# A change to a kernel

A Trainium2 kernel in Tile. Each change is traced through the code before it is run; then its result is given, and at the end why.

## The inputs

From the reference program:

~~~python
kernel_name = 'mk_cond_seq_d2_seqx_r4_4bc551'
~~~

The reference program's inputs, by name, type and shape:

~~~text
x: float32 [2, 1024, 288]
cond_1152: float32 [2, 288]
L0_cond_W_qkv: float32 [288, 864]
L0_cond_b_qkv: float32 [864]
L0_cond_W_proj: float32 [288, 288]
L0_cond_b_proj: float32 [288]
L0_cond_W_fc1: float32 [288, 1152]
L0_cond_b_fc1: float32 [1152]
L0_cond_W_fc2: float32 [1152, 288]
L0_cond_b_fc2: float32 [288]
L0_cond_W_ada: float32 [288, 1728]
L0_cond_b_ada: float32 [1728]
L1_cond_qkv_w: float32 [288, 864]
L1_cond_qkv_b: float32 [864]
L1_cond_proj_w: float32 [288, 288]
L1_cond_proj_b: float32 [288]
L1_cond_fc1_w: float32 [288, 1152]
L1_cond_fc1_b: float32 [1152]
L1_cond_fc2_w: float32 [1152, 288]
L1_cond_fc2_b: float32 [288]
L1_cond_ada_w: float32 [288, 1728]
L1_cond_ada_b: float32 [1728]
~~~

## The kernel

This version passes the check below. Parts that the changes do not touch are left out, as marked.

~~~python
from contextlib import ExitStack
import concourse.bass as bass
import concourse.tile as tile
from concourse import mybir
from concourse.masks import make_identity
from concourse._compat import with_exitstack
F32 = mybir.dt.float32
F32R = mybir.dt.float32r
BF16 = mybir.dt.bfloat16
I32 = mybir.dt.int32
AF = mybir.ActivationFunctionType
ALU = mybir.AluOpType
AX = mybir.AxisListType
B, T, C = 2, 1024, 288
H, D = 16, 18
FF = 1152
NT = T // 128
NF = FF // 128
EPS = 1e-6
SCALE = float(D) ** -0.5
SLOT = 2688
NSLOT = 8
VW = 320
PASSES = [
# ... lines 25 to 34 left out
class Gen:
    def __init__(self, g):
        self.g, self.done, self.value = g, False, None
    def step(self):
        if not self.done:
            try:
                next(self.g)
            except StopIteration as e:
                self.done, self.value = True, e.value
@with_exitstack
def tile_dit2(ctx: ExitStack, tc: tile.TileContext, x, cond, *rest):
# ... lines 46 to 48 left out
    W = [dict(zip(names, rest[10 * l : 10 * l + 10])) for l in range(2)]
    const = ctx.enter_context(tc.tile_pool(name="const", bufs=1))
    slots = ctx.enter_context(tc.tile_pool(name="slots", bufs=NSLOT))
    work = ctx.enter_context(tc.tile_pool(name="work", bufs=2))
    psum = ctx.enter_context(tc.tile_pool(name="psum", bufs=2, space=bass.MemoryType.PSUM))
    dram = ctx.enter_context(tc.tile_pool(name="dram", bufs=1, space=bass.MemoryType.DRAM))
    def slot(shape, dt, name):
        return slots.tile(shape, dt, tag="slot", name=name)
    def ps_s(name):
        return psum.tile([128, 1024], F32, tag="S", name=name)
    def ps_t(name):
        return psum.tile([128, 512], F32, tag="T", name=name)
    def ps_m(name):
        return psum.tile([128, 512], F32, tag="M", name=name)
    def stg(shape, dt, name):
        return work.tile(shape, dt, tag="stg", name=name, bufs=5)
    def t288(name):
        return work.tile([128, C], F32, tag="t288", name=name, bufs=3)
    def dma(out, in_):
        if out.dtype == F32R:
            out = out.bitcast(F32)
        if in_.dtype == F32R:
            in_ = in_.bitcast(F32)
        nc.sync.dma_start(out=out, in_=in_)
    ident = const.tile([128, 128], F32, name="ident")
    make_identity(nc, ident)
    pbuf = const.tile([128, 2, 4, 512], F32, name="pbuf")
    qbuf = const.tile([128, 4, T], F32R, name="qbuf")
    kbuf = const.tile([128, 4, 2, T], F32R, name="kbuf")
    pflat = pbuf.rearrange("p a b c -> p (a b c)")
    qflat = qbuf.rearrange("p a t -> p (a t)")
    negones = const.tile([128, 128], F32R, name="negones")
    nc.vector.memset(negones.bitcast(F32), -1.0)
    ones = slot([1, T], F32, "ones")
    nc.vector.memset(ones, 1.0)
    nc.vector.memset(kbuf.bitcast(F32), 0.0)
# ... lines 85 to 87 left out
    od = [dram.tile([T, C], F32, name=f"od{b}") for b in range(B)]
    xs = [dram.tile([T, C], F32, name=f"xs{b}") for b in range(B)]
    csil = const.tile([97, 3, B], F32, name="csil")
    adad = [dram.tile([B, 6, C], F32, name=f"adad{l}") for l in range(2)]
    def prep_cond():
        c6 = work.tile([6, 96], F32, name="c6")
        dma(out=c6, in_=cond.rearrange("b (k p) -> (b k) p", p=96))
        pc = ps_m("pc")
        nc.tensor.transpose(pc[:96, :6], c6, ident[:6, :6])
        ce = work.tile([96, 6], F32, name="ce")
        nc.scalar.activation(ce, pc[:96, :6], AF.Exp, scale=-1.0)
        cd = work.tile([96, 6], F32, name="cd")
        nc.vector.tensor_scalar(cd, ce, 1.0, None, ALU.add)
        cr = work.tile([96, 6], F32, name="cr")
# ... lines 102 to 108 left out
        )
    def ada_rows(l, c0, n):
        wa = slot([97, 3, n * C], F32, f"wa{l}{c0}")
        cols = slice(c0 * C, (c0 + n) * C)
        dma(out=wa[:96], in_=W[l]["W_ada"][:, cols].rearrange("(k p) n -> p k n", p=96))
        dma(out=wa[96:97, 2, :], in_=W[l]["b_ada"][cols].unsqueeze(0))
        row = slot([B, n, C], F32, f"adarow{l}{c0}")
        for i in range(n):
            comp = c0 + i
            pa = ps_m(f"pa{l}{comp}")
            for k in range(3):
                kr = 97 if k == 2 else 96
                nc.tensor.matmul(
                    pa[:B, :C],
                    csil[:kr, k, :],
                    wa[:kr, k, i * C : (i + 1) * C],
                    start=(k == 0),
                    stop=(k == 2),
                )
            nc.vector.tensor_scalar(
                row[:, i, :], pa[:B, :C], 1.0 if comp % 3 == 1 else 0.0, None, ALU.add
            )
        dma(out=adad[l][:, c0 : c0 + n, :], in_=row)
    def ada_load(l, which, b):
        ad = work.tile([128, 3, C], F32, tag="ada", name=f"ada{l}{which}{b}", bufs=4)
        dma(
            out=ad.rearrange("p c n -> p (c n)"),
            in_=adad[l][b, 3 * which : 3 * which + 3, :]
            .rearrange("c n -> (c n)")
            .partition_broadcast(128),
        )
        return ad
    def copy(eng, out, in_):
        if eng == "a":
            nc.scalar.copy(out, in_)
        elif eng == "v":
            nc.vector.tensor_copy(out, in_)
        else:
            nc.gpsimd.tensor_copy(out, in_)
    def sub(eng, out, a, b):
        (nc.vector if eng == "v" else nc.gpsimd).tensor_tensor(out, a, b, ALU.subtract)
    def load_stack(w, c0, n, name, eng="gg", raw=None, wt=None):
        if raw is None:
            raw = slot([128, 5, n], F32, name + "r")
        for dst, r0, k, s0 in (
            (0, 0, 128, 0),
            (1, 0, 128, 128),
            (2, 0, 32, 256),
            (2, 32, 96, 0),
            (3, 0, 128, 96),
# ... lines 159 to 169 left out
    def load_fc2(w, name, eng="gg"):
        raw = slot([128, NF, C], F32, name + "r")
        dma(out=raw, in_=w.rearrange("(k p) n -> p k n", p=128))
        wh = slot([128, NF, C], F32R, name + "h")
        wl = slot([128, NF, C], F32R, name + "l")
        copy(eng[0], wh, raw)
        sub(eng[1], wl, raw, wh.bitcast(F32))
        return wh, wl
    def bcast_bias(v, c0, name):
        t = work.tile([128, C], F32, tag="bias", name=name, bufs=2)
        dma(out=t, in_=v[c0 : c0 + C].partition_broadcast(128))
        return t
    def ln_stats(xt, mv, name):
        st = work.tile([128, 6], F32, tag="st", name="st" + name)
        nc.vector.bn_stats(st, xt)
        nc.vector.bn_aggr(mv, st)
    def ln_rstd(mv, n, name):
        v = work.tile([128, n], F32, tag=f"v{n}", name="v" + name)
        nc.vector.tensor_scalar(v, mv[:, :, 1], EPS, None, ALU.add)
        y = work.tile([128, n], F32, tag=f"y{n}", name="y" + name)
        nc.vector.tensor_scalar(y.bitcast(I32), v.bitcast(I32), 1, None, ALU.arith_shift_right)
        nc.vector.tensor_scalar(
            y.bitcast(I32), y.bitcast(I32), -1, 0x5F3759DF, ALU.mult, ALU.add
        )
        nc.vector.tensor_scalar(v, v, -0.5, None, ALU.mult)
        for i in range(3):
            a = work.tile([128, n], F32, tag=f"a{n}", name=f"a{i}" + name)
            nc.vector.tensor_tensor(a, y, y, ALU.mult)
            nc.vector.tensor_tensor(a, a, v, ALU.mult)
            nc.vector.scalar_tensor_tensor(y, a, 1.5, y, ALU.add, ALU.mult)
        return y
    def ln_apply(xt, mean, rs, sc1, sh, name):
        t = t288("lt" + name)
        nc.vector.scalar_tensor_tensor(t, xt, mean, sc1, ALU.subtract, ALU.mult)
        h = t288("lh" + name)
        nc.vector.scalar_tensor_tensor(h, t, rs, sh, ALU.mult, ALU.add)
        return h
    def split_transpose(src, dst, name, ev):
        sp = work.tile([128, 640], F32R, tag="sp", name="sp" + name)
        spf = sp.bitcast(F32)
        nc.scalar.copy(sp[:, 0:C], src)
        nc.vector.tensor_tensor(sp[:, C : 2 * C], src, spf[:, 0:C], ALU.subtract)
        nc.gpsimd.tensor_copy(sp[:, 576:640], spf[:, 224:288])
        pt = ps_s("pt" + name)
        for i in range(5):
            nc.tensor.transpose(pt[:, 128 * i : 128 * (i + 1)], spf[:, 128 * i : 128 * (i + 1)], ident)
        pv = pt[:, 0:640].rearrange("p (k t) -> p k t", t=128)
        if len(dst.shape) == 4:
            pv = pv.rearrange("p k (i r) -> p k i r", r=16)
        if ev == "a":
            nc.scalar.copy(dst, pv)
        else:
            nc.vector.tensor_copy(dst, pv)
    def phase_q(l, b, L):
        src = x[b] if l == 0 else xs[b]
        hT = [slot([128, 5, 512], F32R, f"hT{l}{b}{i}") for i in range(2)]
        V = slot([128, NT, VW], F32, f"V{l}{b}")
        nc.gpsimd.memset(V, 1.0)
        L.V[b] = V
        qks = dram.tile([32, 2, D, T], F32R, name=f"qks{l}{b}")
        L.qks[b] = qks
        for i in range(NT):
            nm = f"q{l}{b}{i}"
            if i % 4 == 0:
                mv = work.tile([128, 4, 2], F32, tag="mv4", name=f"mv{l}{b}{i}")
                xq = []
                for j in range(4):
                    xt = work.tile([128, C], F32, tag="xt", name=f"xt{nm}{j}", bufs=5)
                    dma(out=xt, in_=src[(i + j) * 128 : (i + j + 1) * 128, :])
                    ln_stats(xt, mv[:, j, :], f"{nm}{j}")
                    xq.append(xt)
                rs = ln_rstd(mv, 4, nm)
            j = i % 4
            h = ln_apply(
                xq[j], mv[:, j, 0:1], rs[:, j : j + 1], L.msa[b][:, 1, :], L.msa[b][:, 0, :], nm
            )
            split_transpose(h, hT[i // 4][:, :, (i % 4) * 128 : (i % 4) * 128 + 128], nm, "va"[i % 2])
            yield
        for half in range(2):
# ... lines 249 to 290 left out
    LEAD = 11
    def phase_a(l, L):
        nblk = B * 8
        pairs = {}
        mx = {}
        acc = {}
        P = {}
# ... lines 298 to 310 left out
        def blk(n):
            return n // 8, (n % 8) // 2, n % 2
        later = []
        def s_tile(s, e):
            n, i = divmod(s, 8)
            b, g, half = blk(n)
            if i == 0 and e == 0:
                mx[n] = work.tile([128, 16], F32, tag="mx", name=f"mx{l}{n}", bufs=3)
            qt, pp = divmod(i, 2)
            qst, kt = pairs[(b, 2 * g + pp)]
            tl = ps_s(f"S{l}{s}{e}")
            q0 = half * 512 + qt * 128
            for c in range(2):
                nc.tensor.matmul(
                    tl[:, 512 * c : 512 * c + 512],
                    qst[0:108, q0 : q0 + 128],
                    kt[0:108, e, 512 * c : 512 * c + 512],
                    start=True,
                    stop=True,
                )
            col = 4 * (2 * pp + e) + qt
            nc.vector.tensor_reduce(mx[n][:, col : col + 1], tl, AX.X, ALU.max)
            if i == 7 and e == 1:
                later.append(lambda: max_rows(n))
        def max_rows(n):
            b, g, half = blk(n)
            pm = ps_m(f"pm{l}{n}")
            nc.tensor.transpose(pm[:16, :128], mx[n], ident)
            mr = work.tile([16, 128], F32R, tag="mr", name=f"mr{l}{n}")
            nc.vector.tensor_scalar(mr, pm[:16, :128], -1.0, None, ALU.mult)
            for i in range(2):
                dma(
                    out=pairs[(b, 2 * g + i)][0][108:110, half * 512 : half * 512 + 512],
                    in_=mr[8 * i : 8 * i + 8, :],
                )
        def st_pair(s, pp):
            n, kt_i = divmod(s, 8)
            b, g, half = blk(n)
            p = P[s] = pbuf[:, s % 2]
            qst, kt = pairs[(b, 2 * g + pp)]
            for e in range(2):
                tl = ps_t(f"T{l}{s}{pp}{e}")
                nc.tensor.matmul(
                    tl,
                    kt[0:110, e, kt_i * 128 : kt_i * 128 + 128],
                    qst[0:110, half * 512 : half * 512 + 512],
                    start=True,
                    stop=True,
                )
                nc.scalar.activation(p[:, 2 * pp + e, :], tl, AF.Exp, scale=SCALE)
        def av_step(s):
            n, kt_i = divmod(s, 8)
            b, g, half = blk(n)
            if kt_i == 0:
                acc[n] = ps_m(f"av{l}{n}")
            p = P.pop(s)
            for j in range(4):
                h = 4 * g + j
                nc.tensor.matmul(
                    acc[n][32 * j : 32 * j + 32, :],
                    L.V[b][:, kt_i, 19 * h : 19 * h + 32],
                    p[:, j, :],
                    start=(kt_i == 0),
                    stop=(kt_i == 7),
                )
            if kt_i == 7:
                ot = stg([128, 512], F32, f"ot{l}{n}")
                nc.scalar.copy(ot, acc.pop(n))
                later.append(lambda: finish(n, ot))
        def finish(n, ot):
            b, g, half = blk(n)
            po = ps_m(f"po{l}{n}")
            for q in range(4):
                nc.tensor.transpose(
                    po[:, 128 * q : 128 * q + 128], ot[:, 128 * q : 128 * q + 128], ident
                )
            pv = po.rearrange("p (q j d) -> p q j d", q=4, j=4)
            rd = work.tile([128, 4, 4], F32, tag="rd", name=f"rd{l}{n}")
            nc.vector.reciprocal(rd, pv[:, :, :, D])
            on = work.tile([128, 4, 72], F32, tag="on", name=f"on{l}{n}", bufs=1)
            nc.vector.tensor_tensor(
                on.rearrange("p q (j d) -> p q j d", d=D),
                pv[:, :, :, 0:D],
                rd.unsqueeze(3).to_broadcast([128, 4, 4, D]),
                ALU.mult,
            )
            dma(
                out=od[b][512 * half : 512 * half + 512, 72 * g : 72 * g + 72].rearrange(
                    "(q p) c -> p q c", p=128
                ),
                in_=on,
            )
        nsteps = nblk * 8
        for t in range(-LEAD, nsteps + 1):
# ... lines 405 to 413 left out
            todo, later = later, []
            if 0 <= t < nsteps:
                st_pair(t, 0)
            if 0 < t:
                av_step(t - 1)
            if 0 <= t < nsteps:
                st_pair(t, 1)
            for f in todo:
                f()
            if s < nsteps:
                s_tile(s, 0)
                s_tile(s, 1)
            yield t
        for f in later:
            f()
    def gate_bias(l, b, L):
        g1 = work.tile([128, C], F32, tag="gb1", name=f"gb1{l}{b}", bufs=1)
        nc.gpsimd.tensor_tensor(g1, L.msa[b][:, 2, :], L.bp, ALU.mult)
        g2 = work.tile([128, C], F32, tag="gb2", name=f"gb2{l}{b}", bufs=1)
        nc.gpsimd.tensor_tensor(g2, L.mlp[b][:, 2, :], L.b2, ALU.mult)
        L.gb[b] = (g1, g2)
    def mlp_front(l, b, L, q, rows, osrc):
        if q == 0:
            gate_bias(l, b, L)
        h2 = qflat[:, 1280 * (q % 2) : 1280 * (q % 2) + 1280].rearrange("p (k t) -> p k t", k=5)
        mv = work.tile([128, 2, 2], F32, tag="mv2", name=f"mv2{l}{b}{q}")
        x2 = []
        for i in range(2):
            nm = f"p{l}{b}{q}{i}"
            xt = work.tile([128, C], F32, tag="xt", name="xt" + nm, bufs=5)
            dma(out=xt, in_=rows[i])
            nc.gpsimd.tensor_tensor(xt, xt, L.gb[b][0], ALU.add)
            x2.append(work.tile([128, C], F32, tag="x2", name="x2" + nm, bufs=4))
            oT = work.tile([128, 5, 128], F32R, tag="oT", name="oT" + nm)
            split_transpose(osrc(i), oT, "o" + nm, "v")
            pp = ps_m("pp" + nm)
            for n, (xa, wa, kr) in enumerate(PASSES):
                nc.tensor.matmul(
                    pp[:, :C], oT[:kr, xa, :], L.wp[:kr, wa, :], start=(n == 0), stop=(n == 6)
                )
            t = t288("pt" + nm)
            nc.vector.tensor_tensor(t, pp[:, :C], L.msa[b][:, 2, :], ALU.mult)
            nc.vector.tensor_tensor(x2[i], t, xt, ALU.add)
            ln_stats(x2[i], mv[:, i, :], nm)
            yield
        rs = ln_rstd(mv, 2, f"p{l}{b}{q}")
        for i in range(2):
            nm = f"p{l}{b}{q}{i}"
            h = ln_apply(
                x2[i], mv[:, i, 0:1], rs[:, i : i + 1], L.mlp[b][:, 1, :], L.mlp[b][:, 0, :], nm
            )
            split_transpose(h, h2[:, :, i * 128 : i * 128 + 128], "h" + nm, "a")
            nc.gpsimd.tensor_tensor(x2[i], x2[i], L.gb[b][1], ALU.add)
            yield
        return h2, x2
    def mlp_back(l, b, L, q, h2, x2, dst):
        gelu = AF.Gelu_apprx_tanh if l == 0 else AF.Gelu
        gh = slot([128, NF, 256], F32R, f"gh{l}{b}{q}")
        gl = slot([128, NF, 256], F32R, f"gl{l}{b}{q}")
        for m in range(NF):
            pf = ps_t(f"pf{l}{b}{q}{m}")
            wt = L.w1[m // 3]
            mo = (m % 3) * 128
            for n, (xa, wa, kr) in enumerate(PASSES):
                nc.tensor.matmul(
                    pf[:, :256],
                    wt[:kr, wa, mo : mo + 128],
                    h2[:kr, xa, :],
                    start=(n == 0),
                    stop=(n == 6),
                )
            g = stg([128, 256], F32, f"g{l}{b}{q}{m}")
            bias = L.b1[:, m : m + 1]
            nc.scalar.activation(g, pf[:, :256], gelu, bias=bias)
            nc.scalar.activation(gh[:, m, :], pf[:, :256], gelu, bias=bias)
            nc.vector.tensor_tensor(gl[:, m, :], g, gh[:, m, :].bitcast(F32), ALU.subtract)
            yield
        for i in range(2):
            po = ps_m(f"pz{l}{b}{q}{i}")
            c = slice(i * 128, i * 128 + 128)
            for k in range(NF):
                for n, (g, w) in enumerate(((gh, L.w2h), (gh, L.w2l), (gl, L.w2h))):
                    nc.tensor.matmul(
                        po[:, :C],
                        g[:, k, c],
                        w[:, k, :],
                        start=(k == 0 and n == 0),
                        stop=(k == NF - 1 and n == 2),
                    )
            t = t288(f"zt{l}{b}{q}{i}")
            nc.vector.tensor_tensor(t, po[:, :C], L.mlp[b][:, 2, :], ALU.mult)
            y = t288(f"y{l}{b}{q}{i}")
            nc.vector.tensor_tensor(y, t, x2[i], ALU.add)
            dma(out=dst[i], in_=y)
            yield
    def rows0(t, b, q):
        return [t[b][(2 * q + i) * 128 : (2 * q + i + 1) * 128, :] for i in range(2)]
    def front0(b, q, L):
        def osrc(i):
            ox = work.tile([128, C], F32, tag="ox", name=f"ox{b}{q}{i}")
            dma(out=ox, in_=rows0(od, b, q)[i])
            return ox
        return mlp_front(0, b, L, q, rows0(x, b, q), osrc)
    QPARTS = (0, 1, 0, 1, 0, 2)
    KPARTS = (0, 0, 1, 1, 2, 0)
    def make_masks():
        mq = slot([8, 16 * 256], BF16, "mq")
        m1 = slot([8, 8, 32], F32, "m1")
        nc.vector.tensor_copy(m1, ident[:8, :8].unsqueeze(2).to_broadcast([8, 8, 32]))
        nc.vector.tensor_copy(
            mq.rearrange("p (h n) -> p h n", h=16),
            m1.rearrange("p i r -> p (i r)").unsqueeze(1).to_broadcast([8, 16, 256]),
        )
        mk = slot([8, 16 * 256], BF16, "mk")
        nc.vector.tensor_scalar(mk, mq, -1.0, 1e30, ALU.add, ALU.mult)
        md = dram.tile([2, 8, 16 * 256], BF16, name="md")
        dma(out=md[0], in_=mq)
        dma(out=md[1], in_=mk)
        return md
    def phase_q1(b, qtr, L):
        hT = qflat[:, 2560:3840].rearrange("p (k t) -> p k t", k=5)
        for i in range(2):
            nm = f"r{b}{qtr}{i}"
            xt = work.tile([128, C], F32, tag="xt", name="xt" + nm, bufs=5)
            t0 = qtr * 256 + i * 128
            dma(out=xt, in_=xs[b][t0 : t0 + 128, :])
            mv = work.tile([128, 1, 2], F32, tag="mv1", name="mv" + nm)
            ln_stats(xt, mv[:, 0, :], nm)
            rs = ln_rstd(mv, 1, nm)
            h = ln_apply(xt, mv[:, 0, 0:1], rs, L.msa[b][:, 1, :], L.msa[b][:, 0, :], nm)
            dst = hT.rearrange("p k (i o r) -> p o k i r", i=8, o=2)[:, i]
            split_transpose(h, dst, nm, "va"[i % 2])
            yield
        qkd = dram.tile([32, 3, D, 256], BF16, name=f"qkd{b}{qtr}")
        vd = L.vd[b]
        L.qkd[b, qtr] = qkd
        for mt in range(7):
            mm = min(126, 3 * C - mt * 126)
            wt, wo = L.wqkv[mt // 2], (mt % 2) * 126
            pq = ps_m(f"pq{b}{qtr}{mt}")
            for n, (xa, wa, kr) in enumerate(PASSES):
                nc.tensor.matmul(
# ... lines 556 to 581 left out
    kturn = [0]
    def kview(dt):
        i = kturn[0] % 2
        kturn[0] += 1
        t = kbuf[:, 2 * i : 2 * i + 2].rearrange("p a e t -> p (a e t)")
        return t.bitcast(dt)
    def phase_v1(b, L):
        vt = kview(F32).rearrange("p (h n) -> p h n", h=16)
        nc.gpsimd.memset(vt, 1.0)
        for c in range(4):
            dma(
                out=vt[32 * c : 32 * c + 18],
                in_=L.vd[b][:, :, 256 * c : 256 * c + 256].rearrange("h d n -> d h n"),
            )
        vf = vt.rearrange("p h (i r) -> p (h i) r", r=32)
        L.V = pbuf.rearrange("p o b c -> p o (b c)").rearrange("p o (r c d) -> p o r c d", r=16, c=4)
        for r in range(0, 32, 4):
            pv = ps_m(f"pv{b}{r}")
            for i in range(4):
                nc.tensor.transpose(pv[:, 128 * i : 128 * i + 128], vf[:, :, r + i], ident)
            dst = L.V[:, r // 16, r % 16 : r % 16 + 4].rearrange("p r c d -> p (r c d)")
            if r % 8:
                nc.scalar.copy(dst, pv)
            else:
                nc.vector.tensor_copy(dst, pv)
            yield
    def phase_a1(b, qtr, L, md):
        qkd = L.qkd[b, qtr]
        nm = f"{b}{qtr}"
        kv = kview(BF16).rearrange("p (w h n) -> p w h n", w=2, h=16)
        st = []
        for w, parts in enumerate((QPARTS, KPARTS)):
            t = kv[:, w]
            for k, part in enumerate(parts):
                dma(
                    out=t[18 * k : 18 * k + 18],
                    in_=qkd[16 * w : 16 * w + 16, part].rearrange("h d n -> d h n"),
                )
            dma(out=t[108:116].rearrange("p h n -> p (h n)"), in_=md[w])
            st.append(t.rearrange("p h (i r) -> p (h i) r", r=32))
        qs, ks = st
        yield
        res = []
        for o in range(2):
            on = f"{nm}{o}"
            def grp(t, j, m):
                return t[0:116, :, 16 * o + 4 * m + j]
            mx = work.tile([128, 2, 8], F32, tag="mx1", name="mx" + on)
            for half in range(2):
                ps = ps_s(f"s{half}" + on)
                for i in range(8):
                    m, j = divmod(half * 8 + i, 4)
                    nc.tensor.matmul(
                        ps[:, 128 * i : 128 * i + 128], grp(qs, j, m), grp(ks, j, m), start=True, stop=True
                    )
                nc.vector.tensor_reduce(
                    mx[:, half, :], ps.rearrange("p (g n) -> p g n", n=128), AX.X, ALU.max
                )
            yield
            av = ps_m("av" + on)
            for m in range(4):
                dg = stg([128, 4, 128], F32R, f"dg{m}" + on)
                for j in range(4):
                    i = 4 * m + j
                    nc.vector.tensor_scalar(
                        dg[:, j, :], ident, mx[:, i // 8, i % 8 : i % 8 + 1], None, ALU.mult
                    )
                pt = ps_t(f"t{m}" + on)
                nc.tensor.matmul(pt, negones, dg.rearrange("p j n -> p (j n)"), start=True, stop=False)
                for j in range(4):
                    nc.tensor.matmul(
                        pt[:, 128 * j : 128 * j + 128],
                        grp(ks, j, m),
                        grp(qs, j, m),
                        start=False,
                        stop=(j == 3),
                    )
                P = stg([128, 512], F32, f"P{m}" + on)
                nc.scalar.activation(P, pt, AF.Exp, scale=SCALE)
                for j in range(4):
                    nc.tensor.matmul(
                        av[32 * j : 32 * j + 32, 128 * m : 128 * m + 128],
                        L.V[:, o, 4 * m + j, qtr, :],
                        P[:, 128 * j : 128 * j + 128],
                        start=True,
                        stop=True,
                    )
                yield
            ot = stg([128, 512], F32, "ot" + on)
            nc.scalar.copy(ot, av)
            po = ps_m("po" + on)
            for m in range(4):
                nc.tensor.transpose(
                    po[:, 128 * m : 128 * m + 128], ot[:, 128 * m : 128 * m + 128], ident
                )
            pj = po.rearrange("p (g d) -> p g d", d=32)
            rd = work.tile([128, 16], F32, tag="rd1", name="rd" + on)
            nc.vector.reciprocal(rd, pj[:, :, D])
            ox = work.tile([128, C], F32, tag="ox", name="ox" + on)
            nc.vector.tensor_tensor(
                ox.rearrange("p (g d) -> p g d", d=D),
                pj[:, :, 0:D],
                rd.unsqueeze(2).to_broadcast([128, 16, D]),
                ALU.mult,
            )
            res.append(ox)
            yield
        return res
    def rows1(t, b, qtr):
        v = t[b].rearrange("(h r) c -> h r c", r=64)
        return [v[:, 8 * g : 8 * g + 8, :] for g in (2 * qtr, 2 * qtr + 1)]
    def load_q_weights(l, L):
        w = W[l]
        L.wqk0 = load_stack(w["W_qkv"], 0, 378, f"wqk0{l}", "av")
        L.wqk1 = load_stack(w["W_qkv"], 378, 198, f"wqk1{l}", "av")
        L.wv = load_stack(w["W_qkv"], 576, 288, f"wv{l}", "ag")
        L.bqk = work.tile([128, 5], F32, tag="bqk", name=f"bqk{l}", bufs=1)
        dma(
            out=L.bqk[:126, 0:4], in_=w["b_qkv"][0:504].rearrange("(m p) -> p m", p=126)
        )
        dma(out=L.bqk[:72, 4:5], in_=w["b_qkv"][504:576].unsqueeze(1))
        L.bv = bcast_bias(w["b_qkv"], 2 * C, "bv")
    def load_q_weights1(L):
        w = W[1]
        L.wqkv = []
        for i in range(4):
            n = min(252, 864 - 252 * i)
            raw = pflat[:, 1280 * (i % 3) : 1280 * (i % 3) + 5 * n].rearrange("p (k n) -> p k n", k=5)
            wt = kbuf[:, i].rearrange("p e t -> p (e t)")[:, : 7 * n].rearrange("p (k n) -> p k n", k=7)
            L.wqkv.append(load_stack(w["W_qkv"], 252 * i, n, f"wqkv{i}", "ag", raw, wt))
        L.bqkv = work.tile([128, 7], F32, tag="bqkv", name="bqkv", bufs=1)
        dma(out=L.bqkv[:126, 0:6], in_=w["b_qkv"][0:756].rearrange("(m p) -> p m", p=126))
        dma(out=L.bqkv[:108, 6:7], in_=w["b_qkv"][756:864].unsqueeze(1))
    def load_p_weights(l, L, eng):
        w = W[l]
        L.wp = load_stack(w["W_proj"], 0, C, f"wp{l}", eng)
        L.bp = bcast_bias(w["b_proj"], 0, "bp")
        yield
        L.w1 = []
        for i in range(3):
            L.w1.append(load_stack(w["W_fc1"], 384 * i, 384, f"w1{l}{i}", eng))
            yield
        L.w2h, L.w2l = load_fc2(w["W_fc2"], f"w2{l}", eng)
        L.b1 = work.tile([128, NF], F32, tag="b1", name=f"b1{l}", bufs=1)
        dma(out=L.b1, in_=w["b_fc1"].rearrange("(m p) -> p m", p=128))
        L.b2 = bcast_bias(w["b_fc2"], 0, "b2")
    def drain(g):
        while True:
            try:
                next(g)
            except StopIteration as e:
                return e.value
    def weave(*gens):
        gens = [(g if isinstance(g, Gen) else Gen(g), n) for g, n in gens]
        while not all(g.done for g, _ in gens):
            for g, n in gens:
                for _ in range(n):
                    g.step()
        return [g.value for g, _ in gens]
    prep_cond()
    L = L0 = Block()
    L.V, L.qks, L.gb = [None] * B, [None] * B, [None] * B
    ada_rows(0, 0, 3)
    load_q_weights(0, L)
    L.msa = [ada_load(0, 0, b) for b in range(B)]
    drain(phase_q(0, 0, L))
    ada_rows(0, 3, 3)
    L.mlp = [ada_load(0, 1, b) for b in range(B)]
    A = phase_a(0, L)
    order = tc.manual_schedule(engines={mybir.EngineType.PE})
    order.__enter__()
    Q = phase_q(0, 1, L)
    for i in range(LEAD):
        next(A)
        for _ in range(3):
            next(Q, None)
    drain(Q)
    pw = load_p_weights(0, L, "gg")
    fr = Gen(front0(0, 0, L))
    for t in A:
        if t in (66, 74, 82, 98, 106):
            next(pw, None)
        if t == 10:
            ada_rows(1, 0, 3)
            ada_rows(1, 3, 3)
        if t == 12:
            md = make_masks()
        if t >= 118:
            fr.step()
    order.__exit__(None, None, None)
    P0 = [(b, q) for b in range(B) for q in range(4)]
    L = L1 = Block()
    L.gb = [None] * B
    L.qkd = {}
    L.vd = [dram.tile([16, D, T], F32, name=f"vd{b}") for b in range(B)]
    (cur,) = weave((fr, 1))
    for i, (b, q) in enumerate(P0):
        back = mlp_back(0, b, L0, q, *cur, rows0(xs, b, q))
        fr = front0(*P0[i + 1], L0) if i + 1 < len(P0) else iter(())
        if b == 1:
            if q == 0:
                load_q_weights1(L1)
                L1.msa = [ada_load(1, 0, b) for b in range(B)]
            _, cur, _ = weave((back, 1), (fr, 1), (phase_q1(0, q, L1), 1))
        else:
            _, cur = weave((back, 1), (fr, 1))
    pw = load_p_weights(1, L, "ag")
    for qtr in range(4):
        weave((phase_q1(1, qtr, L), 1), (pw, 1))
    drain(pw)
    L.mlp = [ada_load(1, 1, b) for b in range(B)]
    drain(phase_v1(0, L))
    ox = drain(phase_a1(0, 0, L, md))
    for i, (b, q) in enumerate(P0):
        fr = mlp_front(1, b, L, q, rows1(xs, b, q), lambda i: ox[i])
        if i + 1 < len(P0):
            nb, nq = P0[i + 1]
            if nq == 0:
                drain(phase_v1(nb, L))
            cur, nox = weave((fr, 1), (phase_a1(nb, nq, L, md), 2))
        else:
            cur = drain(fr)
            nox = None
        drain(mlp_back(1, b, L, q, *cur, rows1(out, b, q)))
        ox = nox
_INS = [
    "x",
    "cond_1152",
# ... lines 810 to 830 left out
_OUTS = [((2, 1024, 288), "float32")]
def kernel(**inputs):
# ... lines 833 to 839 left out
    for name in _INS:
        a = _np.ascontiguousarray(inputs[name])
        arrays[f"in_{name}_dram"] = a
        args.append(nc.dram_tensor(f"in_{name}_dram", a.shape, _mybir.dt.from_np(a.dtype), kind="ExternalInput").ap())
    for i, (shape, dtype) in enumerate(_OUTS):
        dt = _mybir.dt.from_np(_np.dtype(dtype))
        args.append(nc.dram_tensor(f"out_{i}_dram", shape, dt, kind="ExternalOutput").ap())
# ... lines 847 to 852 left out
~~~

## The check

Each version is built for the chip and then run in the instruction-level simulator with its race detector on. The run must end, and the outputs must be finite and agree with the reference within bounds. A version can fail by a data race, a semaphore race, a deadlock, NaN or inf, wrong values, a read of memory that it has not written, or a refusal by the build. The simulator fills memory that was never written with NaN and refuses most reads of bytes that still belong to an earlier tile. Tile gives a tile its slot at its first write; tiles of one tag take their slots in the order in which the code first writes them, while other ready work may be reordered; a deadlock over slots is found when the kernel is built. The race detector takes semaphore waits and drains, with what follows from them, as order. Queue order serves between TensorE's matmuls and transposes, except in the row-tile case below; on another engine it does not order a compute instruction's write after an earlier compute instruction's read, whatever the distance. It also counts as data races, when nothing orders them, two engines on one PSUM bank and 32-partition quadrant, reads included; two matmuls from different row tiles of one tiling mode into one bank and quadrant; and two Pool instructions in which different Q7 cores both read or both write the same 16 partitions, the cores being counted from each operand's start partition. A wait on an engine's compute instruction covers its earlier compute instructions. Most reads of SBUF or PSUM bytes last written under another tensor's name are refused, padding included.

## Change 1, to the kernel above

~~~diff
--- before.py
+++ after.py
@@ -61,7 +61,7 @@
     def ps_m(name):
         return psum.tile([128, 512], F32, tag="M", name=name)
     def stg(shape, dt, name):
-        return work.tile(shape, dt, tag="stg", name=name, bufs=5)
+        return work.tile(shape, dt, tag="stg", name=name, bufs=4)
     def t288(name):
         return work.tile([128, C], F32, tag="t288", name=name, bufs=3)
     def dma(out, in_):
@@ -77,8 +77,6 @@
     kbuf = const.tile([128, 4, 2, T], F32R, name="kbuf")
     pflat = pbuf.rearrange("p a b c -> p (a b c)")
     qflat = qbuf.rearrange("p a t -> p (a t)")
-    negones = const.tile([128, 128], F32R, name="negones")
-    nc.vector.memset(negones.bitcast(F32), -1.0)
     ones = slot([1, T], F32, "ones")
     nc.vector.memset(ones, 1.0)
     nc.vector.memset(kbuf.bitcast(F32), 0.0)
@@ -204,22 +202,23 @@
         h = t288("lh" + name)
         nc.vector.scalar_tensor_tensor(h, t, rs, sh, ALU.mult, ALU.add)
         return h
-    def split_transpose(src, dst, name, ev):
-        sp = work.tile([128, 640], F32R, tag="sp", name="sp" + name)
+    def split(src, name):
+        sp = work.tile([128, 640], F32R, tag="sp", name="sp" + name, bufs=4)
         spf = sp.bitcast(F32)
         nc.scalar.copy(sp[:, 0:C], src)
         nc.vector.tensor_tensor(sp[:, C : 2 * C], src, spf[:, 0:C], ALU.subtract)
         nc.gpsimd.tensor_copy(sp[:, 576:640], spf[:, 224:288])
+        return spf
+    def transpose(spf, dst, name, ev):
         pt = ps_s("pt" + name)
         for i in range(5):
             nc.tensor.transpose(pt[:, 128 * i : 128 * (i + 1)], spf[:, 128 * i : 128 * (i + 1)], ident)
         pv = pt[:, 0:640].rearrange("p (k t) -> p k t", t=128)
         if len(dst.shape) == 4:
             pv = pv.rearrange("p k (i r) -> p k i r", r=16)
-        if ev == "a":
-            nc.scalar.copy(dst, pv)
-        else:
-            nc.vector.tensor_copy(dst, pv)
+        copy(ev, dst, pv)
+    def split_transpose(src, dst, name, ev):
+        transpose(split(src, name), dst, name, ev)
     def phase_q(l, b, L):
         src = x[b] if l == 0 else xs[b]
         hT = [slot([128, 5, 512], F32R, f"hT{l}{b}{i}") for i in range(2)]
@@ -234,7 +233,7 @@
                 mv = work.tile([128, 4, 2], F32, tag="mv4", name=f"mv{l}{b}{i}")
                 xq = []
                 for j in range(4):
-                    xt = work.tile([128, C], F32, tag="xt", name=f"xt{nm}{j}", bufs=5)
+                    xt = work.tile([128, C], F32, tag="xt", name=f"xt{nm}{j}", bufs=4)
                     dma(out=xt, in_=src[(i + j) * 128 : (i + j + 1) * 128, :])
                     ln_stats(xt, mv[:, j, :], f"{nm}{j}")
                     xq.append(xt)
@@ -387,7 +386,8 @@
             pv = po.rearrange("p (q j d) -> p q j d", q=4, j=4)
             rd = work.tile([128, 4, 4], F32, tag="rd", name=f"rd{l}{n}")
             nc.vector.reciprocal(rd, pv[:, :, :, D])
-            on = work.tile([128, 4, 72], F32, tag="on", name=f"on{l}{n}", bufs=1)
+            on = work.tile([128, C], F32, tag="ox", name=f"on{l}{n}")
+            on = on.rearrange("p (q c) -> p q c", q=4)
             nc.vector.tensor_tensor(
                 on.rearrange("p q (j d) -> p q j d", d=D),
                 pv[:, :, :, 0:D],
@@ -414,15 +414,15 @@
             todo, later = later, []
             if 0 <= t < nsteps:
                 st_pair(t, 0)
-            if 0 < t:
-                av_step(t - 1)
-            if 0 <= t < nsteps:
-                st_pair(t, 1)
             for f in todo:
                 f()
             if s < nsteps:
                 s_tile(s, 0)
                 s_tile(s, 1)
+            if 0 <= t < nsteps:
+                st_pair(t, 1)
+            if 0 < t:
+                av_step(t - 1)
             yield t
         for f in later:
             f()
@@ -437,34 +437,45 @@
             gate_bias(l, b, L)
         h2 = qflat[:, 1280 * (q % 2) : 1280 * (q % 2) + 1280].rearrange("p (k t) -> p k t", k=5)
         mv = work.tile([128, 2, 2], F32, tag="mv2", name=f"mv2{l}{b}{q}")
-        x2 = []
-        for i in range(2):
-            nm = f"p{l}{b}{q}{i}"
-            xt = work.tile([128, C], F32, tag="xt", name="xt" + nm, bufs=5)
+        x2, xin, so, sh = [], [], [], []
+        nms = [f"p{l}{b}{q}{i}" for i in range(2)]
+        for i, nm in enumerate(nms):
+            xt = work.tile([128, C], F32, tag="xt", name="xt" + nm, bufs=4)
             dma(out=xt, in_=rows[i])
             nc.gpsimd.tensor_tensor(xt, xt, L.gb[b][0], ALU.add)
+            xin.append(xt)
             x2.append(work.tile([128, C], F32, tag="x2", name="x2" + nm, bufs=4))
-            oT = work.tile([128, 5, 128], F32R, tag="oT", name="oT" + nm)
-            split_transpose(osrc(i), oT, "o" + nm, "v")
+            so.append(split(osrc(i), "o" + nm))
+        yield
+        oT = []
+        for i, nm in enumerate(nms):
+            oT.append(work.tile([128, 5, 128], F32R, tag="oT", name="oT" + nm))
+            transpose(so[i], oT[i], "o" + nm, "v")
+            yield
+        for i, nm in enumerate(nms):
             pp = ps_m("pp" + nm)
             for n, (xa, wa, kr) in enumerate(PASSES):
                 nc.tensor.matmul(
-                    pp[:, :C], oT[:kr, xa, :], L.wp[:kr, wa, :], start=(n == 0), stop=(n == 6)
+                    pp[:, :C], oT[i][:kr, xa, :], L.wp[:kr, wa, :], start=(n == 0), stop=(n == 6)
                 )
             t = t288("pt" + nm)
             nc.vector.tensor_tensor(t, pp[:, :C], L.msa[b][:, 2, :], ALU.mult)
-            nc.vector.tensor_tensor(x2[i], t, xt, ALU.add)
+            nc.vector.tensor_tensor(x2[i], t, xin[i], ALU.add)
             ln_stats(x2[i], mv[:, i, :], nm)
-            yield
+            if i == 0:
+                yield
         rs = ln_rstd(mv, 2, f"p{l}{b}{q}")
-        for i in range(2):
-            nm = f"p{l}{b}{q}{i}"
+        for i, nm in enumerate(nms):
             h = ln_apply(
                 x2[i], mv[:, i, 0:1], rs[:, i : i + 1], L.mlp[b][:, 1, :], L.mlp[b][:, 0, :], nm
             )
-            split_transpose(h, h2[:, :, i * 128 : i * 128 + 128], "h" + nm, "a")
+            sh.append(split(h, "h" + nm))
             nc.gpsimd.tensor_tensor(x2[i], x2[i], L.gb[b][1], ALU.add)
-            yield
+        yield
+        for i, nm in enumerate(nms):
+            transpose(sh[i], h2[:, :, i * 128 : i * 128 + 128], "h" + nm, "a")
+            if i == 0:
+                yield
         return h2, x2
     def mlp_back(l, b, L, q, h2, x2, dst):
         gelu = AF.Gelu_apprx_tanh if l == 0 else AF.Gelu
@@ -488,24 +499,23 @@
             nc.scalar.activation(gh[:, m, :], pf[:, :256], gelu, bias=bias)
             nc.vector.tensor_tensor(gl[:, m, :], g, gh[:, m, :].bitcast(F32), ALU.subtract)
             yield
+        pz = ps_s(f"pz{l}{b}{q}")
+        terms = [(k, g, w) for k in range(NF) for g, w in ((gh, L.w2h), (gh, L.w2l), (gl, L.w2h))]
         for i in range(2):
-            po = ps_m(f"pz{l}{b}{q}{i}")
-            c = slice(i * 128, i * 128 + 128)
-            for k in range(NF):
-                for n, (g, w) in enumerate(((gh, L.w2h), (gh, L.w2l), (gl, L.w2h))):
-                    nc.tensor.matmul(
-                        po[:, :C],
-                        g[:, k, c],
-                        w[:, k, :],
-                        start=(k == 0 and n == 0),
-                        stop=(k == NF - 1 and n == 2),
-                    )
+            po = pz[:, 512 * i : 512 * i + C]
+            for n, (k, g, w) in enumerate(terms):
+                nc.tensor.matmul(
+                    po, g[:, k, i * 128 : i * 128 + 128], w[:, k, :], start=(n == 0), stop=(n == 26)
+                )
+                if n % 9 == 8 and n < 26:
+                    yield
             t = t288(f"zt{l}{b}{q}{i}")
-            nc.vector.tensor_tensor(t, po[:, :C], L.mlp[b][:, 2, :], ALU.mult)
+            nc.vector.tensor_tensor(t, po, L.mlp[b][:, 2, :], ALU.mult)
             y = t288(f"y{l}{b}{q}{i}")
             nc.vector.tensor_tensor(y, t, x2[i], ALU.add)
             dma(out=dst[i], in_=y)
-            yield
+            if i == 0:
+                yield
     def rows0(t, b, q):
         return [t[b][(2 * q + i) * 128 : (2 * q + i + 1) * 128, :] for i in range(2)]
     def front0(b, q, L):
@@ -524,26 +534,31 @@
             mq.rearrange("p (h n) -> p h n", h=16),
             m1.rearrange("p i r -> p (i r)").unsqueeze(1).to_broadcast([8, 16, 256]),
         )
-        mk = slot([8, 16 * 256], BF16, "mk")
-        nc.vector.tensor_scalar(mk, mq, -1.0, 1e30, ALU.add, ALU.mult)
-        md = dram.tile([2, 8, 16 * 256], BF16, name="md")
+        mk = slot([10, 16 * 256], BF16, "mk")
+        nc.vector.memset(mk, 1.0)
+        nc.vector.tensor_scalar(mk[:8], mq, -1.0, 1e30, ALU.add, ALU.mult)
+        md = [dram.tile([n, 16 * 256], BF16, name=f"md{n}") for n in (8, 10)]
         dma(out=md[0], in_=mq)
         dma(out=md[1], in_=mk)
         return md
     def phase_q1(b, qtr, L):
         hT = qflat[:, 2560:3840].rearrange("p (k t) -> p k t", k=5)
+        sp = []
         for i in range(2):
             nm = f"r{b}{qtr}{i}"
-            xt = work.tile([128, C], F32, tag="xt", name="xt" + nm, bufs=5)
+            xt = work.tile([128, C], F32, tag="xt", name="xt" + nm, bufs=4)
             t0 = qtr * 256 + i * 128
             dma(out=xt, in_=xs[b][t0 : t0 + 128, :])
             mv = work.tile([128, 1, 2], F32, tag="mv1", name="mv" + nm)
             ln_stats(xt, mv[:, 0, :], nm)
             rs = ln_rstd(mv, 1, nm)
             h = ln_apply(xt, mv[:, 0, 0:1], rs, L.msa[b][:, 1, :], L.msa[b][:, 0, :], nm)
+            sp.append(split(h, nm))
+        yield
+        for i in range(2):
             dst = hT.rearrange("p k (i o r) -> p o k i r", i=8, o=2)[:, i]
-            split_transpose(h, dst, nm, "va"[i % 2])
-            yield
+            transpose(sp[i], dst, f"r{b}{qtr}{i}", "va"[i])
+        yield
         qkd = dram.tile([32, 3, D, 256], BF16, name=f"qkd{b}{qtr}")
         vd = L.vd[b]
         L.qkd[b, qtr] = qkd
@@ -617,62 +632,61 @@
                     out=t[18 * k : 18 * k + 18],
                     in_=qkd[16 * w : 16 * w + 16, part].rearrange("h d n -> d h n"),
                 )
-            dma(out=t[108:116].rearrange("p h n -> p (h n)"), in_=md[w])
+            dma(out=t[108 : 116 + 2 * w].rearrange("p h n -> p (h n)"), in_=md[w])
             st.append(t.rearrange("p h (i r) -> p (h i) r", r=32))
         qs, ks = st
         yield
-        res = []
+        mrow = []
         for o in range(2):
             on = f"{nm}{o}"
-            def grp(t, j, m):
-                return t[0:116, :, 16 * o + 4 * m + j]
-            mx = work.tile([128, 2, 8], F32, tag="mx1", name="mx" + on)
+            mx = work.tile([128, 16], F32, tag="mx1", name="mx" + on)
             for half in range(2):
                 ps = ps_s(f"s{half}" + on)
                 for i in range(8):
-                    m, j = divmod(half * 8 + i, 4)
+                    r = 16 * o + 8 * half + i
                     nc.tensor.matmul(
-                        ps[:, 128 * i : 128 * i + 128], grp(qs, j, m), grp(ks, j, m), start=True, stop=True
-                    )
-                nc.vector.tensor_reduce(
-                    mx[:, half, :], ps.rearrange("p (g n) -> p g n", n=128), AX.X, ALU.max
-                )
-            yield
-            av = ps_m("av" + on)
-            for m in range(4):
-                dg = stg([128, 4, 128], F32R, f"dg{m}" + on)
-                for j in range(4):
-                    i = 4 * m + j
-                    nc.vector.tensor_scalar(
-                        dg[:, j, :], ident, mx[:, i // 8, i % 8 : i % 8 + 1], None, ALU.mult
-                    )
-                pt = ps_t(f"t{m}" + on)
-                nc.tensor.matmul(pt, negones, dg.rearrange("p j n -> p (j n)"), start=True, stop=False)
-                for j in range(4):
-                    nc.tensor.matmul(
-                        pt[:, 128 * j : 128 * j + 128],
-                        grp(ks, j, m),
-                        grp(qs, j, m),
-                        start=False,
-                        stop=(j == 3),
-                    )
-                P = stg([128, 512], F32, f"P{m}" + on)
-                nc.scalar.activation(P, pt, AF.Exp, scale=SCALE)
-                for j in range(4):
-                    nc.tensor.matmul(
-                        av[32 * j : 32 * j + 32, 128 * m : 128 * m + 128],
-                        L.V[:, o, 4 * m + j, qtr, :],
-                        P[:, 128 * j : 128 * j + 128],
+                        ps[:, 128 * i : 128 * i + 128],
+                        qs[0:116, :, r],
+                        ks[0:116, :, r],
                         start=True,
                         stop=True,
                     )
+                nc.vector.tensor_reduce(
+                    mx[:, 8 * half : 8 * half + 8], ps.rearrange("p (g n) -> p g n", n=128), AX.X, ALU.max
+                )
+                if half:
+                    mh = work.tile([128, 2, 16], BF16, tag="mh", name="mh" + on)
+                    nc.vector.tensor_scalar(mh[:, 0, :], mx, -1.0, None, ALU.mult)
+                    nc.vector.scalar_tensor_tensor(
+                        mh[:, 1, :], mx, -1.0, mh[:, 0, :], ALU.mult, ALU.subtract
+                    )
+                    for k in range(2):
+                        dma(out=qs[116 + k : 117 + k, :, 16 * o : 16 * o + 16], in_=mh[:, k, :])
                 yield
-            ot = stg([128, 512], F32, "ot" + on)
-            nc.scalar.copy(ot, av)
+        av = [None, None]
+        P = {}
+        res = []
+        def av_step(o, m):
+            if m == 0:
+                av[o] = ps_m(f"av{nm}{o}")
+            for j in range(4):
+                nc.tensor.matmul(
+                    av[o][32 * j : 32 * j + 32, 128 * m : 128 * m + 128],
+                    L.V[:, o, 4 * m + j, qtr, :],
+                    P[o, m][:, 128 * j : 128 * j + 128],
+                    start=True,
+                    stop=True,
+                )
+            if m == 3:
+                ot = stg([128, 512], F32, f"ot{nm}{o}")
+                nc.scalar.copy(ot, av[o])
+                av[o] = ot
+        def finish(o):
+            on = f"{nm}{o}"
             po = ps_m("po" + on)
             for m in range(4):
                 nc.tensor.transpose(
-                    po[:, 128 * m : 128 * m + 128], ot[:, 128 * m : 128 * m + 128], ident
+                    po[:, 128 * m : 128 * m + 128], av[o][:, 128 * m : 128 * m + 128], ident
                 )
             pj = po.rearrange("p (g d) -> p g d", d=32)
             rd = work.tile([128, 16], F32, tag="rd1", name="rd" + on)
@@ -685,7 +699,28 @@
                 ALU.mult,
             )
             res.append(ox)
+        units = [(o, m) for o in range(2) for m in range(4)]
+        for n, (o, m) in enumerate(units):
+            pt = ps_t(f"t{nm}{o}{m}")
+            for j in range(4):
+                r = 16 * o + 4 * m + j
+                nc.tensor.matmul(
+                    pt[:, 128 * j : 128 * j + 128],
+                    ks[0:118, :, r],
+                    qs[0:118, :, r],
+                    start=True,
+                    stop=True,
+                )
+            P[o, m] = stg([128, 512], F32, f"P{nm}{o}{m}")
+            nc.scalar.activation(P[o, m], pt, AF.Exp, scale=SCALE)
+            if n:
+                av_step(*units[n - 1])
+            if n == 6:
+                finish(0)
             yield
+        av_step(1, 3)
+        yield
+        finish(1)
         return res
     def rows1(t, b, qtr):
         v = t[b].rearrange("(h r) c -> h r c", r=64)
@@ -748,7 +783,8 @@
     ada_rows(0, 3, 3)
     L.mlp = [ada_load(0, 1, b) for b in range(B)]
     A = phase_a(0, L)
-    order = tc.manual_schedule(engines={mybir.EngineType.PE})
+    PE, ACT = mybir.EngineType.PE, mybir.EngineType.Activation
+    order = tc.manual_schedule(engines={PE})
     order.__enter__()
     Q = phase_q(0, 1, L)
     for i in range(LEAD):
@@ -757,6 +793,7 @@
             next(Q, None)
     drain(Q)
     pw = load_p_weights(0, L, "gg")
+    P0 = [(b, q) for b in range(B) for q in range(4)]
     fr = Gen(front0(0, 0, L))
     for t in A:
         if t in (66, 74, 82, 98, 106):
@@ -766,44 +803,62 @@
             ada_rows(1, 3, 3)
         if t == 12:
             md = make_masks()
-        if t >= 118:
+        if t >= 120:
             fr.step()
     order.__exit__(None, None, None)
-    P0 = [(b, q) for b in range(B) for q in range(4)]
+    order = tc.manual_schedule(engines={PE, ACT})
+    order.__enter__()
+    def run(pattern, **gens):
+        for c in pattern.replace(" ", ""):
+            if gens[c] is not None:
+                gens[c].step()
+        for c, g in gens.items():
+            while c != "A" and g is not None and not g.done:
+                g.step()
     L = L1 = Block()
     L.gb = [None] * B
     L.qkd = {}
     L.vd = [dram.tile([16, D, T], F32, name=f"vd{b}") for b in range(B)]
-    (cur,) = weave((fr, 1))
+    load_q_weights1(L1)
+    run("", F=fr)
     for i, (b, q) in enumerate(P0):
-        back = mlp_back(0, b, L0, q, *cur, rows0(xs, b, q))
-        fr = front0(*P0[i + 1], L0) if i + 1 < len(P0) else iter(())
-        if b == 1:
+        bk = Gen(mlp_back(0, b, L0, q, *fr.value, rows0(xs, b, q)))
+        fr = Gen(front0(*P0[i + 1], L0)) if i < 7 else None
+        if i == 2:
+            L1.msa = [ada_load(1, 0, b) for b in range(B)]
+        qn = Gen(phase_q1(*P0[i - 2], L1)) if i >= 2 else None
+        run("FBBFFQBBFBFBBQBBQ QBFQBQFBQBQBQB", B=bk, F=fr, Q=qn)
+    pw = Gen(load_p_weights(1, L, "ag"))
+    for i in (6, 7):
+        run("QQWQQWQQWQQWQ", Q=Gen(phase_q1(*P0[i], L)), W=pw)
+    L.mlp = [ada_load(1, 1, b) for b in range(B)]
+    def attn(i):
+        def g():
+            b, q = P0[i]
             if q == 0:
-                load_q_weights1(L1)
-                L1.msa = [ada_load(1, 0, b) for b in range(B)]
-            _, cur, _ = weave((back, 1), (fr, 1), (phase_q1(0, q, L1), 1))
+                yield from phase_v1(b, L)
+            return (yield from phase_a1(b, q, L, md))
+        return Gen(g())
+    def front1(i, ox):
+        b, q = P0[i]
+        return Gen(mlp_front(1, b, L, q, rows1(xs, b, q), lambda k: ox[k]))
+    an = [attn(i) for i in range(8)]
+    run("", X=an[0])
+    fr = front1(0, an[0].value)
+    run("AAAAAAAA FFF AA F A F AA F A F AAA", A=an[1], F=fr)
+    for i, (b, q) in enumerate(P0):
+        bk = Gen(mlp_back(1, b, L, q, *fr.value, rows1(out, b, q)))
+        pv = an[i + 1] if i < 7 else None
+        ac = an[i + 2] if i < 6 else None
+        pre = "A" * (9 if i == 2 else 1)
+        if pv is not None:
+            bk.step()
+            run("X", X=pv)
+            fr = front1(i + 1, pv.value)
         else:
-            _, cur = weave((back, 1), (fr, 1))
-    pw = load_p_weights(1, L, "ag")
-    for qtr in range(4):
-        weave((phase_q1(1, qtr, L), 1), (pw, 1))
-    drain(pw)
-    L.mlp = [ada_load(1, 1, b) for b in range(B)]
-    drain(phase_v1(0, L))
-    ox = drain(phase_a1(0, 0, L, md))
-    for i, (b, q) in enumerate(P0):
-        fr = mlp_front(1, b, L, q, rows1(xs, b, q), lambda i: ox[i])
-        if i + 1 < len(P0):
-            nb, nq = P0[i + 1]
-            if nq == 0:
-                drain(phase_v1(nb, L))
-            cur, nox = weave((fr, 1), (phase_a1(nb, nq, L, md), 2))
-        else:
-            cur = drain(fr)
-            nox = None
-        drain(mlp_back(1, b, L, q, *cur, rows1(out, b, q)))
-        ox = nox
+            fr = None
+        run(pre + "BBFB AFF BABF ABF ABB BABA FF BAABAABAABA", A=ac, B=bk, F=fr)
+    order.__exit__(None, None, None)
 _INS = [
     "x",
     "cond_1152",
~~~

### Trace

1. Hunks in order.
 - stg bufs 5→4. The negones tile is removed.
 - split_transpose becomes split + transpose, with tag "sp" at 4 buffers.
 - xt bufs 5→4.
 - phase_a's `on` moves to tag "ox".
 - In phase_a, todo and s_tile now come before st_pair(t,1) and av_step.
 - mlp_front is staged with more yields. mlp_back's output moves from two M tiles to one S tile, pz.
 - make_masks: mk has 10 rows, and md is two DRAM tiles.
 - phase_q1 is staged.
 - phase_a1: -max goes into rows 116:118 of qs as two bf16 rows, by DMA. The P/av work is pipelined.
 - Driver: fr starts at t>=120. Manual order covers PE and then PE+ACT. String patterns replace weave. load_q_weights1 comes earlier. L1.msa is loaded at i==2.

2. phase_a order. st_pair(t) writes pbuf[t%2], and av_step(t-1) reads the other half. P[t-1] was filled in both pairs one step earlier. finish(n-1) now takes its M tile before acc[n]. acc[n-1] is freed by the `ot` copy one step before, so two M slots suffice. A held av beside other M tiles already occurs (the pa tiles at t==10), so slots come from a free pool rather than by strict rotation. Closed.

3. `on` as [128, 288] viewed "p (q c)" with q=4 gives c=72, as before. front0's ox pair is read by split at once, so nothing holds two "ox" slots across a wait on a third. Closed by `so.append(split(osrc(i), ...))`.

4. Rows 116 and 117: who writes them? For ks, `nc.vector.memset(mk, 1.0)` then `mk[:8]`; the DMA to t[108:118] carries ones in the last two rows. For qs, `dma(out=qs[116 + k : 117 + k, :, 16*o : 16*o+16], in_=mh[:, k, :])` covers all r over o=0,1, with partition p of mh going to index p. Both precede the 0:118 matmuls in the code. Rounding of the maximum shifts a whole query row and cancels in the division by the sum column. mh's bf16 outputs are plain elementwise VectorE results. Closed.

5. pz: 512*i starts each half in its own bank, and 288 columns fit. `start=(n == 0)` clears that bank only; the Trainium skill gives the cleared region as one bank by the written quadrants. VectorE's read of half 0 and TensorE's writes to half 1 lie in different banks. Closed.

6. Step counts of the layer 0 pattern "FBBFFQBBFBFBBQBBQ QBFQBQFBQBQBQB".
 - mlp_front takes 7 steps: F1 loads and splits, F2 and F3 transposes, F4 pp0, F5 pp1 + rstd + splits, F6, F7.
 - mlp_back takes 15: B1 to B9 are the m loop, then six pz pieces.
 - sp: so0/so1 are freed at F2/F3. Q's two plus sh's two make 4, the limit. Closed.

7. xs rows: at i=2 Q is phase_q1(0,0), reading rows 0:256 written by mlp_back at i=0. Closed.

8. Tag "ada", `bufs=4`. The first four tiles are L0.msa[0], L0.msa[1], L0.mlp[0] and L0.mlp[1]. Now `if i == 2: L1.msa = [ada_load(1, 0, b) ...]` asks for a fifth and a sixth. Which of the four is free by then?
 - L0.msa[1] and L0.mlp[1] serve b=1, from i=3 on.
 - L0.mlp[0] is read by mlp_back(0,3) at i=3.
 - L0.msa[0] is read by `nc.vector.tensor_tensor(t, pp[:, :C], L.msa[b][:, 2, :], ALU.mult)` in front0(0,3). At i=2, `front0(*P0[i + 1], L0)` is P0[3]=(0,3), so that front runs inside the very same run().

 So the fifth tile gets its slot only after F5 of i=2. In the old code the load came at b==1, q==0 (i=4), when both b=0 tiles had no readers left.

9. Does anything before F5 need the fifth tile? Q1 at i=2 is phase_q1(0,0): `ln_apply(..., L.msa[b][:, 1, :], L.msa[b][:, 0, :], nm)` with b=0 reads L1.msa[0], and split follows with `nc.scalar.copy(sp[:, 0:C], src)` on ScalarE. Q1 stands sixth in the pattern, before F4 and F5. `manual_schedule(engines={PE, ACT})` keeps ScalarE in code order.
 - ScalarE order: F1 copies, B1 and B2 gelus, Q1 copies, B3, B4, B5 gelus and on. F2 and F3 evacuate on VectorE ("v").
 - TensorE order: B1, B2, F2, F3, (Q1 has none), B3, B4, F4, B5, F5.

10. Can TensorE reach F5 while ScalarE stands at Q1's copy? Each B step takes `pf = ps_t(...)`, tag T, two buffers. B1's and B2's pf are freed by gelus ahead of Q1. B3 and B4 then take both T slots; their readers `nc.scalar.activation(g, pf...)` and `gh` stand behind Q1's copy. F4 uses an M tile and passes. B5 needs a third T slot, which waits for B3's activations. TensorE is in code order, so F5's pp matmuls stay behind B5.

 The loop: Q1's copy waits for h, which waits for the L1.msa[0] load, which waits for L0.msa[0]'s release. That release waits for F5's multiply, then F5's matmuls, then B5, then B3's gelu, then Q1's copy. F4's multiply alone does not release the tile, since F5's also reads it. The cycle is closed on every schedule that respects the two manual orders.

11. Remaining places. In layer 1, phase_a1 takes 15 steps, 14 of them in the mixed run, and the last (finish(1)) comes through run("X"). ox of an[i+1] is consumed at F1 before finish(0) of an[i+2] at A12. phase_v1(1) starts after an[3] has ended, so pbuf is free. In stg, ot, two P tiles and g make 4, with no holder waiting on a fifth. x2: two pairs in 4 buffers. No further fault.

12. Weighing: the reused row 116 operands, pz and the pipelined attention hold up. The ada slots at i==2 do not: the load was moved two iterations earlier than its slot can be released, and with ScalarE's fixed order that wait is part of a cycle. It is a slot deadlock, expected to be found when the kernel is built, ahead of any simulation.

Verdict before the run: it deadlocks (chance of passing: 4 in 100).

### Result

The version deadlocked.

~~~text
DeadlockException: Deadlock detected!
Tile b11_8514 (needed by I-8515, InstDMACopy from kernel.py::72) is waiting for a slot of tag 'b1' of pool 'work' (bufs=1); all of that tag's slots are held by b10_4224.
Tile gb201_5939 (needed by I-5940, InstTensorTensor from kernel.py::433) is waiting for a slot of tag 'gb2' of pool 'work' (bufs=1); all of that tag's slots are held by gb200_4562.
Tile ada100_5446 (needed by I-5447, InstDMACopy from kernel.py::72) is waiting for a slot of tag 'ada' of pool 'work' (bufs=4); all of that tag's slots are held by ada000_168, ada001_170, ada010_627, ada011_629.
Tile b2_8516 (needed by I-8517, InstDMACopy from kernel.py::72) is waiting for a slot of tag 'bias' of pool 'work' (bufs=2); all of that tag's slots are held by b2_4226, bp_8351.
Tile xtp0100_5942 (needed by I-5943, InstDMACopy from kernel.py::72) is waiting for a slot of tag 'xt' of pool 'work' (bufs=4); all of that tag's slots are held by xtp0030_5451, xtp0031_5461, xtr000_5513, xtr001_5545.
Tile ox110_6433 (needed by I-6434, InstDMACopy from kernel.py::72) is waiting for a slot of tag 'ox' of pool 'work' (bufs=2); all of that tag's slots are held by ox100_5946, ox101_5956.
Tile pf0024_5615 (needed by I-5616, InstMatmult from kernel.py::489) is waiting for a slot of tag 'T' of pool 'psum' (bufs=2); all of that tag's slots are held by pf0022_5577, pf0023_5589.
If the tiles on a line above must be live at the same time, raise bufs= for their tag or give some of them another tag.
  line 902, in kernel: with _tile.TileContext(nc, schedule_with_timeline_sim=True) as tc:
~~~

## Trying a fix

Steps 8 to 10 found this: ada100_5446 waits on ada000_168, and pf0024_5615 waits behind pf0022_5577 and pf0023_5589. The repair puts the first Q after the fifth F, needing no fifth ada slot of 3456 bytes in a nearly full SBUF.

~~~diff
--- before.py
+++ after.py
@@ -828,5 +828,5 @@
             L1.msa = [ada_load(1, 0, b) for b in range(B)]
         qn = Gen(phase_q1(*P0[i - 2], L1)) if i >= 2 else None
-        run("FBBFFQBBFBFBBQBBQ QBFQBQFBQBQBQB", B=bk, F=fr, Q=qn)
+        run("FBBFFBBFBFQBBQBBQ QBFQBQFBQBQBQB", B=bk, F=fr, Q=qn)
     pw = Gen(load_p_weights(1, L, "ag"))
     for i in (6, 7):
~~~

ScalarE now meets the Q copy after all the gelus and splits that F5 needs, so L0.msa[0] is released first. L1.msa[1] takes the slot of L0.mlp[0] during i=3 and is first read at i=6. The sp tiles still number four: so0 and so1 are freed at F2 and F3, before Q asks. No tile grows. The remaining risk is a wrong value, race or slot wait in layer 1 that the deadlock hid. Chance of passing: 80 in 100.

The patched version passed the check.

The run confirms the cause and the new letter order, and no second fault showed; the patched version was not run on a chip. The patch cures the fault for the check. `phase_q1`'s first step now comes five letters later in every run from i=2 to i=7, although only i=2 deadlocked. Starting both the `L1.msa` load and `phase_q1` at i=3 is another place, untested. "nearly full SBUF" rests partly on left-out lines.

## Why change 1 failed

A slot is freed only after its tile's last accessor, while the engines named in `manual_schedule` keep code order; this comes from how the language hands out slots and from the code. Before the change, `L1.msa` was loaded at `b == 1`, `q == 0`, after every reader of the two b=0 tiles, and only TensorE had a fixed order, which ended before the layer 0 MLP loop.

On a chip. The build stops while the instructions are being ordered, so no program exists and nothing reaches a chip.

The trace in hindsight. Steps 8 to 10 decided it: the fifth `ada` tile, ScalarE's fixed order, and the third T slot.

Step 12's "two iterations earlier than its slot can be released" is false. The load moved from i=4 to i=2, but by step 8 the slot of L0.msa[0] would be released after F5 of i=2 itself. That is why moving one letter within the pattern was enough.

Step 11's "14 of them in the mixed run" holds only for `an[2]` to `an[7]`, and for `an[4]` only after the eight steps of `phase_v1`. `an[0]` is drained by `run("", X=an[0])`, and the 17 A letters of the next run finish all 15 steps of `an[1]`.

The patched version keeps `pz`, rows 116:118 and the `ox` slots as the change wrote them, and it passed with them.

To carry over. When a load is moved earlier into a tag whose slots are full, find the last reader of the tile that must leave. Then check, under each engine's fixed order, whether that reader waits, directly or through other engines and slots, on work needing the new tile.
